# A change to a kernel

A Trainium2 kernel in raw Bass. Each change is traced through the code before it is run; then its result is given, and at the end why.

## The inputs

From the reference program:

~~~python
kernel_name = 'mk_xattn_seq_d1_seqx_r2_5eebc4'
~~~

The reference program's inputs, by name, type and shape:

~~~text
x: float32 [2, 2048, 512]
ctx_768: float32 [2, 77, 384]
mask_BxS2_if1: int32 [2, 77]
L0_xattn_Wq: float32 [512, 4096]
L0_xattn_Wk: float32 [384, 4096]
L0_xattn_Wv: float32 [384, 4096]
L0_xattn_Wo: float32 [4096, 512]
L0_xattn_gamma: float32 [512]
L0_xattn_beta: float32 [512]
~~~

## The kernel

This version passes the check below. Parts that the changes do not touch are left out, as marked.

~~~python
from contextlib import ExitStack
import concourse.bass as bass
from concourse import mybir
F32 = mybir.dt.float32
F32R = mybir.dt.float32r
I32 = mybir.dt.int32
ALU = mybir.AluOpType
ACT = mybir.ActivationFunctionType
AX_X = mybir.AxisListType.X
P = 128
BANK = 512
EPS = 1e-5
# ... lines 13 to 15 left out
class Shapes:
    def __init__(self, x_tiles, ctx_t, w_proj, w_out, mask):
# ... lines 18 to 21 left out
        self.toks = ctx_t.shape[2]
        self.batches, self.keys = mask.shape
        self.heads = w_proj.shape[0]
        self.dim = w_proj.shape[2] * P
        self.dim_t = self.dim // P
        self.row = self.heads * self.keys
        self.half = self.row // 2
        self.key_t = -(-self.row // P)
        self.per_batch = self.tiles // self.batches
        assert self.toks == self.batches * self.keys and self.half <= BANK and self.heads % 2 == 0
        assert 2 * self.toks <= BANK and self.model <= BANK and self.dim_t == self.model_t == 4
        assert self.batches == 2
    def key_rows(self, j):
        return min(P, self.row - j * P)
def transposes_during(s):
    plan, j = [], 0
    for h in range(s.heads + 1):
        ready = []
        while j < s.key_t and j * P + s.key_rows(j) <= s.keys * h:
            ready += [(j, b) for b in range(s.batches)]
# ... lines 42 to 44 left out
def build(nc, x_tiles, x_rows, ctx_t, wk, wq_t, wv, wo, mask, gamma, beta, out):
    s = Shapes(x_tiles, ctx_t, wk, wo, mask)
    T, H, USES = s.tiles, s.heads, 2 * s.heads
    W_RING, XT_RING, X_RING, OUT_RING = 3, 2, 3, 3
    CHUNK = 2
# ... lines 50 to 56 stand in the diff
    T1, T2, T4, T3 = range(4)
# ... lines 58 to 64 stand in the diff
    groups = [g for part in plan for g in part]
    group_no = {g: n for n, g in enumerate(groups)}
    with ExitStack() as stack:
        def sb(name, shape, dt=F32):
            return stack.enter_context(nc.sbuf_tensor(name, shape, dt))
        def sem(name):
            return stack.enter_context(nc.semaphore(name))
        ctx_sb = sb("ctx_sb", [P, s.ctx_t, s.toks])
        with ExitStack() as split:
            ctx_split = split.enter_context(nc.sbuf_tensor("ctx_split", [P, s.ctx_t, 2 * s.toks], F32R))
        t_lo1 = sb("t_lo1", [P, 3, KT, s.half], F32R)
# ... lines 76 to 78 left out
        mask_sb = sb("mask_sb", [P, s.toks], I32)
        mask_low = sb("mask_low", [P, s.toks])
# ... lines 81 to 84 left out
        with ExitStack() as late:
            def lt(name, shape, dt=F32):
                return late.enter_context(nc.sbuf_tensor(name, shape, dt))
            xo_lo0 = lt("xo_lo0", [P, 7, KT, P], F32R)
            x_sum = lt("x_sum", [P, 4, KT, P])
            xo_hi0 = lt("xo_hi0", [P, 7, KT, P], F32R)
            xo_lo1 = lt("xo_lo1", [P, 7, KT, P], F32R)
            lt("gap0", [P, 256])
            xo_hi1 = lt("xo_hi1", [P, 7, KT, P], F32R)
            lt("gap1", [P, 256])
            mask_bias = lt("mask_bias", [P, s.batches, s.half])
# ... lines 96 to 98 left out
        with ExitStack() as raw:
            w_proj_sb = [raw.enter_context(nc.sbuf_tensor(f"w_proj{n}", [P, s.dim_t, s.ctx_t, P], F32))
                         for n in range(W_RING)]
            w_out_sb = [raw.enter_context(nc.sbuf_tensor(f"w_out{n}", [P, s.model_t, s.dim_t, P], F32))
                        for n in range(W_RING)]
        w_proj_lo = [sb(f"w_proj_lo{n}", [P, s.dim_t, s.ctx_t, P], F32R) for n in range(W_RING)]
        w_out_lo = [sb(f"w_out_lo{n}", [P, s.model_t, s.dim_t, P], F32R) for n in range(W_RING)]
        with ExitStack() as values:
            v_t0 = values.enter_context(nc.sbuf_tensor("v_t0", [P, s.dim_t, s.toks], F32))
            values.enter_context(nc.sbuf_tensor("gap6", [P, s.dim_t, s.toks], F32))
            v_t = [v_t0, values.enter_context(nc.sbuf_tensor("v_t1", [P, s.dim_t, s.toks], F32))]
        kv_t = [sb(f"kv_t{n}", [P, s.dim_t, 2 * s.toks], F32R) for n in range(2)]
        with ExitStack() as spare:
# ... lines 112 to 123 stand in the diff
                         for n in range(2)]
        t_hi0 = sb("t_hi0", [P, 3, KT, s.half], F32R)
        t_lo0 = sb("t_lo0", [P, 3, KT, s.half], F32R)
        t_hi1 = sb("t_hi1", [P, 3, KT, s.half], F32R)
        t_hi, t_lo = [t_hi0, t_hi1], [t_lo0, t_lo1]
        c12 = sb("c12", [P, s.half])
        sb("gap2", [P, 288])
        prob1 = sb("prob1", [P, s.row])
        neg_max = [sb(f"neg_max{n}", [P, H]) for n in range(2)]
        sums = [sb(f"sums{n}", [P, H]) for n in range(2)]
        inv_sums = sb("inv_sums", [P, H])
# ... lines 135 to 138 left out
        with nc.sbuf_tensor("w_out_hi0", [P, s.model_t, s.dim_t, P], F32R) as w_out_hi0, \
                nc.sbuf_tensor("vw_t", [P, s.model_t, s.batches, s.row], F32) as vw_t:
            w_out_hi = [w_out_hi0, w_out_hi1]
        c2 = sb("c2", [P, s.row])
        u2_w2 = sb("u2_w2", [P, 2, s.half])
        u2, w2 = u2_w2[:, 0, :], u2_w2[:, 1, :]
# ... lines 145 to 151 stand in the diff
        centred = [sb(f"centred{n}", [P, s.model]) for n in range(2)]
        out_sb = [sb(f"out_sb{n}", [P, s.model]) for n in range(OUT_RING)]
        var_eps = [var_eps0, sb("var_eps1", [P, 1])]
        rstd = [rstd0, sb("rstd1", [P, 1])]
        stats_last = sb("stats_last", [P, 2, 6])
        pairs = [stack.enter_context(nc.psum_tensor(f"pair{n}", [P, 2, 512], F32)) for n in range(4)]
# ... lines 158 to 164 left out
        ps_proj = pairs[0:2]
        ps_outp = pairs[2:4]
        def ps_vw(h, b):
            return (ps_proj[1] if h < H - 1 else ps_proj[0] if h < H else ps_outp[1])[:, b, :]
        ld_ctx, ld_mask, ld_gamma, ld_beta = sem("ld_ctx"), sem("ld_mask"), sem("ld_gamma"), sem("ld_beta")
        ld_first = [sem(f"ld_first{n}") for n in range(s.dim_t)]
        ld_second = [sem(f"ld_second{n}") for n in range(s.dim_t)]
        ld_third = [sem(f"ld_third{n}") for n in range(2)]
        ld_w_proj = [sem(f"ld_w_proj{n}") for n in range(W_RING)]
        ld_w_out = [sem(f"ld_w_out{n}") for n in range(W_RING)]
        ld_xt = [sem(f"ld_xt{n}") for n in range(XT_RING)]
        ld_x = [sem(f"ld_x{n}") for n in range(X_RING)]
        stored = [sem(f"stored{n}") for n in range(OUT_RING)]
        stored_last = sem("stored_last")
        pe_proj, pe_outp, pe_vw = sem("pe_proj"), sem("pe_outp"), sem("pe_vw")
        pe_pt, pe_out = sem("pe_pt"), sem("pe_out")
        pe_last, pe_prod = sem("pe_last"), sem("pe_prod")
        act_ctx_hi, act_p_hi, act_o_hi = sem("act_ctx_hi"), sem("act_p_hi"), sem("act_o_hi")
        act_kv_hi, act_a_hi, act_vw_t, act_vw_hi = sem("act_kv_hi"), sem("act_a_hi"), sem("act_vw_t"), sem("act_vw_hi")
        act_exp, act_pt_hi = sem("act_exp"), sem("act_pt_hi")
        act_scaled, act_t_hi, act_xo_hi, act_s1 = sem("act_scaled"), sem("act_t_hi"), sem("act_xo_hi"), sem("act_s1")
        act_x = sem("act_x")
        act_exp_a, act_seed, pe_open = sem("act_exp_a"), sem("act_seed"), sem("pe_open")
        dve_mask, dve_ctx_lo, dve_o_lo = sem("dve_mask"), sem("dve_ctx_lo"), sem("dve_o_lo")
        dve_kv_lo, dve_rest = sem("dve_kv_lo"), sem("dve_rest")
        dve_a_lo, dve_vw_lo = sem("dve_a_lo"), sem("dve_vw_lo")
        dve_max, dve_inv, dve_prob = sem("dve_max"), sem("dve_inv"), sem("dve_prob")
# ... lines 192 to 202 stand in the diff
        def halves_of(t):
            return t.rearrange("p (a n) -> p a n", a=2)
        def use(n, ring):
            return DMA_INC * (n // ring + 1)
        def first(pair):
            return pair[:, :, 0:s.toks]
        def second(pair):
            return pair[:, :, s.toks:2 * s.toks]
        def by_batch(ap):
            return ap.rearrange("p m (b k) -> p m b k", b=s.batches)
# ... lines 213 to 216 left out
        def half_cols(w, half):
            return w[:, 2 * half:2 * half + 2, :, :]
        def block_of(chunk, tile, half):
            cols = slice(half * KT * P, (half + 1) * KT * P)
            return xt_in[chunk % XT_RING][:, tile, cols].rearrange("p (k q) -> p k q", q=P)
        def right(a, b, half, cols):
            return a[:, half * KT:(half + 1) * KT, b, cols * s.half:(cols + 1) * s.half]
        def t_at(t, a, n, b):
            return right(a, b, 0, 1) if n == T3 else t[b][:, n, :, :]
        def whole(u):
# ... lines 227 to 236 stand in the diff
            return kv_full[u] if u < FULL_OUT else v_t[u % 2][:, :, :]
        def nth_product(p, n):
            return PRODUCTS * p + n
        def s3_done(p):
            return nth_product(p, 5 if p < 2 else 4)
        def c11_done(p):
            return nth_product(p, 4 if p < 2 else 5)
        def use_w_out(u):
# ... lines 245 to 254 stand in the diff
            hi = [[right(a_hi, b, half, cols).bitcast(F32) for cols in range(2)] for half in range(2)]
            lo = [[right(a_lo, b, half, cols).bitcast(F32) for cols in range(2)] for half in range(2)]
            return [(y, hi[0][1], hi[0][0], ALU.subtract), (z, y, lo[0][1], ALU.add), (x, z, lo[0][0], ALU.subtract),
                    (z, hi[1][1], x, ALU.subtract), (y, z, lo[1][1], ALU.add),
                    (z, hi[1][0], y, ALU.subtract), (x, z, lo[1][0], ALU.add),
                    (z, hi[1][1], hi[0][1], ALU.subtract), (y, z, lo[1][1], ALU.add), (z, y, lo[0][1], ALU.subtract)]
# ... lines 261 to 269 stand in the diff
        block = stack.enter_context(nc.Block())
        @block.sync
        def _(sp):
            xt_v = x_tiles.rearrange("t p k q -> p t (k q)")
            x_v = x_rows.rearrange("(t p) n -> p t n", p=P)
            def load_xt(c):
                if c < XT_RING:
                    sp.wait_ge(act_t_hi, len(T_PARTS))
                    sp.wait_ge(dve_t_lo, len(T_PARTS))
# ... lines 279 to 282 left out
                sp.dma_start(xt_in[c % XT_RING][:, :, :], xt_v[:, CHUNK * c:CHUNK * (c + 1), :])\
# ... lines 284 to 289 left out
            def load_w_proj(u):
                src = (wk, wv)[u // H][u % H]
                if u >= W_RING:
                    sp.wait_ge(pe_proj, 2 * (u - W_RING + 1))
                if u == 0:
                    for m in range(1, s.dim_t, 2):
                        sp.dma_start(tile_cols(w_proj_sb[0], m), tile_cols(src, m)).then_inc(ld_first[m], DMA_INC)
                elif u == 1:
                    for m in range(1, s.dim_t, 2):
                        sp.dma_start(tile_cols(w_proj_sb[1], m), tile_cols(src, m)).then_inc(ld_second[m], DMA_INC)
                else:
                    sp.dma_start(w_proj_sb[u % W_RING][:, :, :, :], src).then_inc(ld_w_proj[u % W_RING], DMA_INC)
            def load_w_out(u):
                src = (wq_t, wo)[u // H][u % H]
                if u >= W_RING:
                    sp.wait_ge(pe_outp, 2 * (u - W_RING + 1))
                if u == 0:
                    for half in range(2):
                        sp.dma_start(half_cols(w_out_sb[0], half), half_cols(src, half)).then_inc(ld_third[half], DMA_INC)
                else:
                    sp.dma_start(w_out_sb[u % W_RING][:, :, :, :], src).then_inc(ld_w_out[u % W_RING], DMA_INC)
            sp.dma_start(ctx_sb[:, :, :], ctx_t).then_inc(ld_ctx, DMA_INC)
            load_w_proj(0)
            for u in range(USES):
                if u + 1 < USES:
# ... lines 315 to 323 left out
            sp.wait_ge(pe_outp, 2 * USES)
            for c in range(X_RING):
                load_x(c)
            for i in range(T + OUT_RING):
# ... lines 328 to 336 left out
                elif t >= 0:
# ... lines 338 to 346 left out
        def _(pe):
            def short_product(pair, bank, w_hi, w_lo, moving, m, tiles):
                steps = [(w, n, k) for k in range(tiles) for w, n in ((w_hi, 2 * s.toks), (w_lo, s.toks))]
# ... lines 350 to 353 left out
                return mm
            def full_product(pair, bank, w, moving, m, tiles):
                for k in range(tiles):
                    mm = pe.matmul(pair[:, bank, 0:s.toks], w[:, m, k, :], moving[:, k, 0:s.toks],
# ... lines 358 to 366 stand in the diff
            def project_full(u):
                for m in range(s.dim_t):
                    half = m // 2
                    if u < 2:
                        pe.wait_ge((ld_first, ld_second)[u][m], DMA_INC)
                    elif m == 0:
                        pe.wait_ge(ld_w_proj[u % W_RING], use_w_proj(u))
                    if m % 2 == 0 and u > 0:
                        wait_kv(u - 1, half)
                    if m == 2 and u > H + 1:
                        pe.wait_ge(dve_vw_lo, sum(len(part) for part in plan[:u - 1 - H]))
                    mm = full_product(ps_proj[half], m % 2, w_proj_sb[u % W_RING], ctx_sb, m, s.ctx_t)
                    if m % 2:
                        mm.then_inc(pe_proj, 1)
            def project(u):
                for m in range(s.dim_t):
# ... lines 383 to 387 left out
                    mm = short_product(ps_proj[half], m % 2, w_proj_hi[u % 2], w_proj_lo[u % W_RING],
# ... lines 389 to 391 left out
            def wait_out(u, half):
                if u < H:
                    pe.wait_ge(dve_a_lo, 2 * u + half + 1)
                elif whole_out(u):
                    pe.wait_ge(act_vw_t, 2 * (u - H) + half + 1)
                else:
                    pe.wait_ge(dve_vw_sum, summed_before(u) + half + 1)
            def out_product_full(u):
                wait_kv(u, 1)
                for m in range(s.model_t):
# ... lines 402 to 404 left out
                    elif m == 0:
                        pe.wait_ge(ld_w_out[u % W_RING], use_w_out(u))
                    if u > 0 and m % 2 == 0:
                        wait_out(u - 1, half)
                    mm = full_product(ps_outp[half], m % 2, w_out_sb[u % W_RING], value_of(u), m, s.dim_t)
# ... lines 410 to 413 left out
                    if m == 1 and u == USES - 1:
                        open_bank_a()
            def out_product(u):
                wait_kv(u, 1)
                for m in range(s.model_t):
# ... lines 419 to 425 stand in the diff
                    if m % 2:
                        mm.then_inc(pe_outp, 1)
                    if m == 2 and u >= H:
                        transpose_vw(u - H)
            def transpose_vw(h):
                for j, b in plan[h]:
                    n, rows = group_no[j, b], s.key_rows(j)
                    pe.wait_ge(act_vw_t, 2 * h)
                    pe.wait_ge(dve_vw_sum, summed_before(H + h))
# ... lines 435 to 438 left out
                    elif h == H - 1:
                        wait_kv(USES - 1, 0)
# ... lines 441 to 444 left out
            def product(p, bank, left, right_hi, right_lo, begin=True):
                hi, lo = xo_hi[p % 2], xo_lo[p % 2]
                passes = [(hi, right_hi), (hi, right_lo), (lo, right_hi)]
                for k in range(KT):
                    for n, (xs, r) in enumerate(passes):
                        mm = pe.matmul(bank[:, 0:s.half], xs[:, left, k, :], r[:, k, :],
                                       start=(begin and k == 0 and n == 0),
                                       stop=(k == KT - 1 and n == len(passes) - 1),
                                       skip_group_check=not begin)
                mm.then_inc(pe_prod, 1)
            def open_bank_a():
                wait_kv(USES - 1, 1)
                pe.wait_ge(dve_vw_lo, sum(len(part) for part in plan[:H - 1]))
                pe.matmul(bank_a[:, 0:s.half], ones[:, 0:P], ones[:, 0:s.half], start=True, stop=True)\
                  .then_inc(pe_open, 1)
            def first_products(p):
                b = batch_of(p)
                if p == 0:
                    pe.wait_ge(act_t_hi, len(T_PARTS))
                    pe.wait_ge(dve_t_lo, len(T_PARTS))
# ... lines 465 to 467 left out
                product(p, bank_a, A11, right(a_hi, b, 0, 0), right(a_lo, b, 0, 0), False)
# ... lines 469 to 472 left out
                product(p, bank_b, S2, t_at(t_hi, a_hi, T2, b), t_at(t_lo, a_lo, T2, b))
                if p == 0:
                    transpose_vw(H)
                    pe.wait_ge(dve_vw_lo, sum(len(part) for part in plan[:H]))
                product(p, bank_d, S1, t_at(t_hi, a_hi, T1, b), t_at(t_lo, a_lo, T1, b))
            def product_on_a(p):
                b = batch_of(p)
                pe.wait_ge(act_s1, p + 1)
                product(p, bank_a, A12, right(a_hi, b, 1, 0), right(a_lo, b, 1, 0), False)
            def product_s3(p):
# ... lines 483 to 486 left out
                product(p, bank_b, S3, t_at(t_hi, a_hi, T3, b), t_at(t_lo, a_lo, T3, b))
# ... lines 488 to 503 left out
            def out_rows(i):
# ... lines 505 to 508 left out
                hi, lo = pt_hi[i % 2], pt_lo[i % 2]
# ... lines 510 to 516 left out
            def last_out_rows():
# ... lines 518 to 520 left out
                hi, lo = pt_hi[LAST % 2], pt_lo[LAST % 2]
# ... lines 522 to 574 left out
        def _(act):
            for w, ld, to in ((wk[0], ld_first, w_proj_sb[0]), (wk[1], ld_second, w_proj_sb[1])):
                for m in range(0, s.dim_t, 2):
                    act.dma_start(tile_cols(to, m), tile_cols(w, m)).then_inc(ld[m], DMA_INC)
            act.dma_start(mask_sb[:, :], mask.rearrange("b k -> (b k)").partition_broadcast(P)).then_inc(ld_mask, DMA_INC)
            def round_ctx():
                act.wait_ge(ld_ctx, DMA_INC)
                act.activation(ctx_split[:, :, 0:s.toks], ctx_sb[:, :, :], ACT.Copy).then_inc(act_ctx_hi, 1)
            def round_w_proj(u):
                act.wait_ge(ld_w_proj[u % W_RING], use_w_proj(u))
                if u >= FULL_PROJ + 2:
                    act.wait_ge(pe_proj, 2 * (u - 1))
                for half in range(2):
                    act.activation(half_cols(w_proj_hi[u % 2], half), half_cols(w_proj_sb[u % W_RING], half),
                                   ACT.Copy).then_inc(act_p_hi, 1)
            def round_w_out(u):
                act.wait_ge(ld_w_out[u % W_RING], use_w_out(u))
                if u > FULL_OUT:
                    act.wait_ge(pe_outp, 2 * (u - 1))
                for half in range(2):
                    act.activation(half_cols(w_out_hi[u % 2], half), half_cols(w_out_sb[u % W_RING], half),
                                   ACT.Copy).then_inc(act_o_hi, 1)
            def round_kv(u):
                if u >= 2:
                    act.wait_ge(pe_outp, 2 * (u - 1))
                to = value_of(u) if whole_out(u) else kv_t[u % 2]
                for half in range(2):
                    act.wait_ge(pe_proj, 2 * u + half + 1)
                    act.activation(to[:, 2 * half:2 * half + 2, 0:s.toks], first(ps_proj[half]),
                                   ACT.Copy, scale=kv_scale[u]).then_inc(act_kv_hi, 1)
            def take_out_product(u, half):
                act.wait_ge(pe_outp, 2 * u + half + 1)
                to, done = (a_hi, act_a_hi) if u < H else (vw_t, act_vw_t)
                act.activation(head_cols(to, half, u % H), by_batch(first(ps_outp[half])), ACT.Copy).then_inc(done, 1)
            def split_vw(h):
                for j, b in plan[h]:
                    rows = s.key_rows(j)
                    act.wait_ge(pe_vw, group_no[j, b] + 1)
                    if rows < P:
                        act.wait_ge(dve_pad, 2 * s.batches)
                    act.activation(vw_hi[0:rows, b, j, :], ps_vw(h, b)[0:rows, 0:s.model], ACT.Copy)\
                       .then_inc(act_vw_hi, 1)
            def seed(p):
                if p == 0:
                    act.wait_ge(pe_open, 1)
                    act.wait_ge(dve_rows, s.batches)
                else:
                    act.wait_ge(act_exp_a, p)
                act.activation(bank_a[:, 0:s.half], mask_bias[:, batch_of(p), :], ACT.Copy).then_inc(act_seed, 1)
# ... lines 624 to 637 left out
            def exps_second(p):
                i = 2 * p + 1
                act.wait_ge(dve_max, i + 1)
                for h in range(H):
                    cols = slice(h * s.keys, (h + 1) * s.keys)
                    e = act.activation(prob[i % 2][:, cols], c2[:, cols], ACT.Exp,
# ... lines 644 to 650 stand in the diff
                act.wait_ge(ld_xt[c % XT_RING], use(c, XT_RING))
                if p >= 2:
                    act.wait_ge(pe_prod, PRODUCTS * (p - 1))
                elif p == 1:
                    act.wait_ge(pe_outp, 2 * (USES - 2))
                else:
                    act.wait_ge(pe_proj, 2 * (USES - 1))
                act.activation(xo_hi[p % 2][:, A11:A12 + 1, :, :],
                               xt_in[c % XT_RING][:, 0, :].rearrange("p (b k q) -> p b k q", b=2, q=P),
                               ACT.Copy).then_inc(act_xo_hi, 1)
                act.activation(xo_hi[p % 2][:, A22, :, :], block_of(c, 1, 1), ACT.Copy).then_inc(act_xo_hi, 1)
            def round_sums(p):
                act.wait_ge(pool_sum, 4 * p + 2)
                act.activation(xo_hi[p % 2][:, S1:S2 + 1, :, :], x_sum[:, 0:2, :, :], ACT.Copy).then_inc(act_xo_hi, 1)
                act.wait_ge(pool_sum, 4 * p + 4)
                act.activation(xo_hi[p % 2][:, S3:S4 + 1, :, :], x_sum[:, 2:4, :, :], ACT.Copy).then_inc(act_xo_hi, 1)
            def copy_s1(p):
# ... lines 668 to 670 left out
                act.activation(s1[:, :], bank_a[:, 0:s.half], ACT.Copy).then_inc(act_s1, 1)
            def split_pt(i):
# ... lines 673 to 675 left out
                act.activation(pt_hi[i % 2][:, :, :], pt_blocks, ACT.Copy).then_inc(act_pt_hi, 1)
            def scale(i):
# ... lines 678 to 680 left out
                act.activation(c, c, ACT.Copy, scale=rstd[i % 2][:, 0:1]).then_inc(act_scaled, 1)
            def scale_first_half(i):
# ... lines 683 to 685 left out
                act.activation(c, c, ACT.Copy, scale=rstd[i % 2][:, 0:1]).then_inc(act_scaled, 1)
            def last_x():
# ... lines 688 to 691 left out
                act.activation(last_ab, halves_of(x_in[c % X_RING][:, LAST % CHUNK, :]), ACT.Copy).then_inc(act_x, 1)
            round_ctx()
            round_kv(0)
            for u in range(USES):
                if u + 1 < USES:
                    round_kv(u + 1)
# ... lines 698 to 710 stand in the diff
                elif u == USES - 1:
                    round_blocks(1)
                take_out_product(u, 0)
                if u == USES - 1:
# ... lines 715 to 724 stand in the diff
            split_vw(H)
            exps_first(0)
            copy_s1(1)
            exps_second(0)
# ... lines 729 to 759 left out
        def _(dve):
            for v in (vw_hi, vw_lo):
                for b in range(s.batches):
                    dve.memset(v[PAD_FROM:P, b, s.key_t - 1, :].bitcast(F32), 0.0).then_inc(dve_pad, 1)
            def split_ctx():
                dve.wait_ge(act_ctx_hi, 1)
                dve.tensor_tensor(ctx_split[:, :, s.toks:2 * s.toks], ctx_sb[:, :, :],
                                  ctx_split[:, :, 0:s.toks].bitcast(F32), ALU.subtract).then_inc(dve_ctx_lo, 1)
            def bias_of_mask():
                dve.wait_ge(ld_mask, DMA_INC)
                dve.tensor_scalar(mask_low[:, :], mask_sb[:, :], 0.0, HALF_LOWEST, ALU.is_equal, ALU.mult)\
# ... lines 771 to 776 stand in the diff
                       .then_inc(dve_o_lo, 1)
            rests = [0]
            def next_rest():
                rests[0] += 1
                return rest[rests[0] % 2]
            def split_kv(u):
                for half in range(2):
                    tiles = kv_t[u % 2][:, 2 * half:2 * half + 2, :]
                    dve.wait_ge(act_kv_hi, 2 * u + half + 1)
                    if whole(u):
                        dve.scalar_tensor_tensor(out=tiles[:, :, s.toks:2 * s.toks], in0=first(ps_proj[half]),
                                                 scalar=kv_scale[u], in1=tiles[:, :, 0:s.toks].bitcast(F32),
                                                 op0=ALU.mult, op1=ALU.subtract).then_inc(dve_kv_lo, 1)
                        continue
                    r = next_rest()
                    dve.scalar_tensor_tensor(out=r[:, :, :], in0=first(ps_proj[half]), scalar=kv_scale[u],
                                             in1=tiles[:, :, 0:s.toks].bitcast(F32), op0=ALU.mult,
                                             op1=ALU.subtract).then_inc(dve_rest, 1)
                    dve.wait_ge(dve_rest, rests[0])
# ... lines 796 to 806 stand in the diff
                    dve.wait_ge(act_a_hi, 2 * u + half + 1)
                    dve.tensor_tensor(head_cols(a_lo, half, u), by_batch(first(pair)),
                                      head_cols(a_hi, half, u).bitcast(F32), ALU.subtract).then_inc(dve_a_lo, 1)
                else:
                    r = by_batch(next_rest()[:, :, :])
                    dve.wait_ge(act_a_hi, 2 * u + half + 1)
                    dve.tensor_tensor(r, by_batch(first(pair)), head_cols(a_hi, half, u).bitcast(F32), ALU.subtract)\
                       .then_inc(dve_rest, 1)
                    dve.wait_ge(dve_rest, rests[0])
                    dve.tensor_tensor(head_cols(a_lo, half, u), by_batch(second(pair)), r, ALU.add)\
                       .then_inc(dve_a_lo, 1)
            def add_out_product(u, half):
                cols = head_cols(vw_t, half, u - H)
                dve.wait_ge(act_vw_t, 2 * (u - H) + half + 1)
                dve.tensor_tensor(cols, by_batch(second(ps_outp[half])), cols, ALU.add).then_inc(dve_vw_sum, 1)
            def split_vw(h, batches=range(s.batches)):
                for j, b in plan[h]:
                    if b not in batches:
                        continue
                    rows = s.key_rows(j)
                    dve.wait_ge(act_vw_hi, group_no[j, b] + 1)
                    if rows < P:
                        dve.wait_ge(dve_pad, 2 * s.batches)
                    dve.tensor_tensor(vw_lo[0:rows, b, j, :], ps_vw(h, b)[0:rows, 0:s.model],
                                      vw_hi[0:rows, b, j, :].bitcast(F32), ALU.subtract).then_inc(dve_vw_lo, 1)
            def bias_rows():
                dve.wait_ge(pe_outp, 2 * (USES - 1))
                dve.wait_ge(dve_mask, 1)
                for b in range(s.batches):
# ... lines 836 to 855 stand in the diff
                                  t_at(t_hi, a_hi, n, b).bitcast(F32), ALU.subtract).then_inc(dve_t_lo, 1)
            def combine_first(p):
                add_u2(p)
                add_w2(p)
            def add_u2(p):
                dve.wait_ge(pe_prod, PRODUCTS * p + 2)
                dve.wait_ge(act_s1, p + 1)
                if p > 0:
                    dve.wait_ge(dve_comb, COMBINED * p)
                dve.tensor_tensor(u2, bank_b[:, 0:s.half], s1[:, :], ALU.add).then_inc(dve_comb, 1)
            def add_w2(p):
                dve.wait_ge(pe_prod, PRODUCTS * p + 3)
                dve.wait_ge(dve_comb, COMBINED * p + 1)
                dve.tensor_tensor(w2, bank_d[:, 0:s.half], u2, ALU.add).then_inc(dve_comb, 1)
            def combine_c22(p):
# ... lines 871 to 874 left out
                dve.tensor_tensor(c2[:, s.half:s.row], bank_b[:, 0:s.half], w2, ALU.add).then_inc(dve_comb, 1)
            def max_of(to, src, heads):
                return dve.tensor_reduce(to, src.rearrange("p (h k) -> p h k", h=heads), AX_X, ALU.max, negate=True)
# ... lines 878 to 883 left out
            def combine_c12(p):
                a = 2 * p
                dve.wait_ge(pe_prod, PRODUCTS * p + 6)
                dve.tensor_tensor(c12[:, :], bank_d[:, 0:s.half], w2, ALU.add).then_inc(dve_comb, 1)
                dve.wait_ge(dve_comb, COMBINED * p + 4)
                max_of(neg_max[a % 2][:, H // 2:H], c12[:, :], H // 2).then_inc(dve_max, 1)
            def combine_c21(p):
                a = 2 * p
                dve.wait_ge(pe_prod, PRODUCTS * p + 7)
                dve.tensor_tensor(c2[:, 0:s.half], bank_b[:, 0:s.half], u2, ALU.add).then_inc(dve_comb, 1)
# ... lines 894 to 906 left out
            def split_pt(i):
                dve.wait_ge(act_pt_hi, i + 1)
                dve.tensor_tensor(pt_lo[i % 2][:, :, :], pt_blocks, pt_hi[i % 2][:, :, :].bitcast(F32),
                                  ALU.subtract).then_inc(dve_pt_lo, 1)
            def residual(i):
# ... lines 912 to 918 left out
                dve.tensor_tensor(y, ps_out[:, i % 2, 0:s.model], x_in[c % X_RING][:, i % CHUNK, :], ALU.add)\
# ... lines 920 to 931 left out
            def add_eps(i):
# ... lines 933 to 936 left out
                dve.tensor_scalar(var_eps[i % 2][:, :], mv[:, 1:2], EPS, None, ALU.add).then_inc(dve_ve, 1)
            def centre(i, y):
# ... lines 939 to 941 left out
                dve.scalar_tensor_tensor(out=centred[i % 2][:, :], in0=y, scalar=mv[:, 0:1], in1=gamma_sb[:, :],
                                         op0=ALU.subtract, op1=ALU.mult).then_inc(dve_centred, 1)
            def finish(i, cols):
                last = i % OUT_RING
                dve.wait_ge(pool_rstd, i + 1)
                dve.wait_ge(dve_centred, i + 1)
                dve.wait_ge(stored[last], DMA_INC * (i // OUT_RING))
                dve.scalar_tensor_tensor(out=out_sb[last][:, cols], in0=centred[i % 2][:, cols],
                                         scalar=rstd[i % 2][:, 0:1], in1=beta_sb[:, cols], op0=ALU.mult,
                                         op1=ALU.add).then_inc(dve_last, 1)
# ... lines 952 to 954 left out
            def last_centre():
# ... lines 956 to 960 left out
                dve.scalar_tensor_tensor(out=halves_of(centred[LAST % 2][:, :]), in0=last_ab, scalar=mv[:, 0:1],
                                         in1=halves_of(gamma_sb[:, :]), op0=ALU.subtract, op1=ALU.mult)\
                   .then_inc(dve_centred, 1)
            split_ctx()
            bias_of_mask()
# ... lines 966 to 1010 stand in the diff
            max_c11(0)
            combine_c22(0)
            combine_c12(0)
            combine_c21(0)
# ... lines 1015 to 1065 left out
        def _(pool):
# ... lines 1067 to 1077 left out
            def shift(i):
# ... lines 1079 to 1081 left out
                pool.tensor_tensor(out_sb[i % OUT_RING][:, :], centred[i % 2][:, :], beta_sb[:, :], ALU.add)\
                    .then_inc(pool_out, 1)
            def shift_first_half(i):
                pool.wait_ge(act_scaled, i + 1)
                pool.wait_ge(stored[i % OUT_RING], DMA_INC * (i // OUT_RING))
                pool.tensor_tensor(out_sb[i % OUT_RING][:, 0:COLS], centred[i % 2][:, 0:COLS], beta_sb[:, 0:COLS],
                                   ALU.add).then_inc(pool_out, 1)
            def block_sums(p):
# ... lines 1090 to 1094 left out
                if p == 0:
                    pool.wait_ge(pe_proj, 2 * (USES - 2))
# ... lines 1097 to 1099 left out
                pool.tensor_tensor(sum1, a21, a22, ALU.add).then_inc(pool_sum, 1)
                pool.wait_ge(pool_sum, 4 * p + 1)
                pool.tensor_tensor(sum2, sum1, a11, ALU.subtract).then_inc(pool_sum, 1)
                pool.tensor_tensor(sum3, a11, a21, ALU.subtract).then_inc(pool_sum, 1)
                pool.wait_ge(pool_sum, 4 * p + 2)
                pool.tensor_tensor(sum4, a12, sum2, ALU.subtract).then_inc(pool_sum, 1)
            def split_block(p, block, count, rounded):
# ... lines 1107 to 1109 left out
                elif p == 1:
                    pool.wait_ge(pe_outp, 2 * USES)
                else:
                    pool.wait_ge(pe_proj, 2 * USES)
                pool.wait_ge(act_xo_hi, SPLITS * p + rounded)
                src = xt_in[c % XT_RING][:, 0, :].rearrange("p (b k q) -> p b k q", b=2, q=P) if count == 2 \
                    else block_of(c, 1, 1).unsqueeze(1)
                blocks = slice(block, block + count)
                pool.tensor_tensor(xo_lo[p % 2][:, blocks, :, :], src, xo_hi[p % 2][:, blocks, :, :].bitcast(F32),
                                   ALU.subtract).then_inc(pool_xo_lo, 1)
            def split_sums(p, block, rounded):
                pool.wait_ge(act_xo_hi, SPLITS * p + rounded)
# ... lines 1122 to 1133 stand in the diff
            split_sums(0, S3, 4)
            split_block(0, A22, 1, 2)
            pool.wait_ge(ld_beta, DMA_INC)
            for p in range(NPAIRS):
                a = 2 * p
# ... lines 1139 to 1154 left out
            for i in range(T - 4, T):
# ... lines 1156 to 1158 left out
                elif i < LAST:
                    shift_first_half(i)
def kernel(x, ctx_768, mask_BxS2_if1, L0_xattn_Wq, L0_xattn_Wk, L0_xattn_Wv, L0_xattn_Wo, L0_xattn_gamma,
# ... lines 1162 to 1165 left out
    batches, queries, model = x.shape
    _, keys, ctx_width = ctx_768.shape
# ... lines 1168 to 1176 left out
    arrays = {
        "x_tiles": x.reshape(batches * queries // P, P, model // P, P).transpose(0, 3, 2, 1),
        "x_rows": x.reshape(batches * queries, model),
        "ctx_t": ctx.reshape(batches * keys, ctx_width // P, P).transpose(2, 1, 0),
# ... lines 1181 to 1192 left out
    out = nc.dram_tensor("out", (batches * queries, model), F32, kind="ExternalOutput").ap()
    build(nc, out=out, **aps)
    result = run_bass_kernel_spmd(nc, [arrays], core_ids=[0])
    return result.results[0]["out"].reshape(batches, queries, model)
~~~

## The check

Each version is built for the chip and then run in the instruction-level simulator with its race detector on. The run must end, and the outputs must be finite and agree with the reference within bounds. A version can fail by a data race, a semaphore race, a deadlock, NaN or inf, wrong values, a read of memory that it has not written, or a refusal by the build. The simulator fills memory that was never written with NaN and refuses most reads of bytes that still belong to an earlier tile. The race detector takes semaphore waits and drains, with what follows from them, as order. Queue order serves between TensorE's matmuls and transposes, except in the row-tile case below; on another engine it does not order a compute instruction's write after an earlier compute instruction's read, whatever the distance. It also counts as data races, when nothing orders them, two engines on one PSUM bank and 32-partition quadrant, reads included; two matmuls from different row tiles of one tiling mode into one bank and quadrant; and two Pool instructions in which different Q7 cores both read or both write the same 16 partitions, the cores being counted from each operand's start partition. A wait on an engine's compute instruction covers its earlier compute instructions. Most reads of SBUF or PSUM bytes last written under another tensor's name are refused, padding included.

## Change 1, to the kernel above

~~~diff
--- before.py
+++ after.py
@@ -50,7 +50,8 @@
     CHUNKS = T // CHUNK
     WARM_UP = 8
     FULL_PROJ, FULL_OUT = 3, 2
-    SPLIT_VALUES = (H, *range(H + 4, USES - 1))
+    SPLIT_VALUES = range(H, USES - 1)
+    POOL_HALVES = ((H + 1, 0), (H + 1, 1), (H + 2, 0), (H + 2, 1), (H + 3, 1))
     FROM_FULL = H + 2
     NPAIRS = T // 2
     A11, A12, A22, S1, S2, S3, S4 = range(7)
@@ -58,7 +59,7 @@
     PRODUCTS, SPLITS, COMBINED = 7, 4, 5
     KT = s.model_t // 2
     T_STEPS = {T1: 3, T2: 5, T4: 7, T3: 10}
-    T_PARTS = [(n, b) for n in (T1, T2, T4, T3) for b in range(s.batches)]
+    T_PARTS = [(n, b) for b in range(s.batches) for n in (T1, T2, T4, T3)]
     t_no = {part: n + 1 for n, part in enumerate(T_PARTS)}
     assert CHUNK == 2 and s.per_batch % 2 == 0
     plan = transposes_during(s)
@@ -112,12 +113,15 @@
             t_tmp3 = spare.enter_context(nc.sbuf_tensor("t_tmp3", [P, KT, s.half], F32))
         rest = [sb(f"rest{n}", [P, 2, s.toks]) for n in range(2)]
         with ExitStack() as spare:
-            t_tmp4 = [spare.enter_context(nc.sbuf_tensor(f"t_tmp4_{b}", [P, KT, s.half], F32)) for b in range(s.batches)]
+            kv_full1 = spare.enter_context(nc.sbuf_tensor("kv_full1", [P, s.dim_t, s.toks], F32))
         w_out_hi1 = sb("w_out_hi1", [P, s.model_t, s.dim_t, P], F32R)
         a_hi = sb("a_hi", [P, s.model_t, s.batches, s.row], F32R)
         a_lo = sb("a_lo", [P, s.model_t, s.batches, s.row], F32R)
         vw_hi = sb("vw_hi", [P, s.batches, s.key_t, s.model], F32R)
         vw_lo = sb("vw_lo", [P, s.batches, s.key_t, s.model], F32R)
+        with ExitStack() as spare:
+            t_tmp_x = [spare.enter_context(nc.sbuf_tensor(f"t_tmp_x{b}", [P, KT, s.half], F32)) for b in range(s.batches)]
+            t_tmp_z = [spare.enter_context(nc.sbuf_tensor(f"t_tmp_z{b}", [P, KT, s.half], F32)) for b in range(s.batches)]
         xt_in = [sb(f"xt_in{n}", [P, CHUNK, s.model]) for n in range(XT_RING)]
         with ExitStack() as early:
             w_proj_hi = [early.enter_context(nc.sbuf_tensor(f"w_proj_hi{n}", [P, s.dim_t, s.ctx_t, P], F32R))
@@ -145,7 +149,7 @@
         prob = [sb("prob0", [P, s.row]), prob1]
         assert s.dim_t * s.toks == s.row
         kv_full = [prob1[:, :].rearrange("p (m k) -> p m k", m=s.dim_t),
-                   t_tmp4[0][:, :, :].rearrange("p a n -> p (a n)").rearrange("p (m k) -> p m k", m=s.dim_t)]
+                   kv_full1[:, :, :]]
         pt_hi = [sb(f"pt_hi{n}", [P, s.key_t, P], F32R) for n in range(2)]
         pt_lo = [sb(f"pt_lo{n}", [P, s.key_t, P], F32R) for n in range(2)]
         sb("gap5", [P, s.model])
@@ -192,11 +196,12 @@
         dve_pt_lo, dve_resid, dve_stats, dve_mv = sem("dve_pt_lo"), sem("dve_resid"), sem("dve_stats"), sem("dve_mv")
         dve_ve, dve_rows, dve_t, dve_t_lo = sem("dve_ve"), sem("dve_rows"), sem("dve_t"), sem("dve_t_lo")
         dve_comb, dve_half_max = sem("dve_comb"), sem("dve_half_max")
-        dve_vw_sum, dve_kv_sum = sem("dve_vw_sum"), sem("dve_kv_sum")
+        dve_vw_sum = sem("dve_vw_sum")
         dve_centred, dve_pad, dve_last = sem("dve_centred"), sem("dve_pad"), sem("dve_last")
         pool_const, pool_p_lo = sem("pool_const"), sem("pool_p_lo")
         pool_rstd, pool_out = sem("pool_rstd"), sem("pool_out")
         pool_sum, pool_xo_lo = sem("pool_sum"), sem("pool_xo_lo")
+        pool_o_lo, pool_t = sem("pool_o_lo"), sem("pool_t")
         LAST = T - 1
         COLS = s.model // 2
         last_ab = ps_scores[0][:, :, 0:COLS]
@@ -227,10 +232,11 @@
             return u < FULL_PROJ or u >= FROM_FULL
         def whole_out(u):
             return u < FULL_OUT or (u >= H and u not in SPLIT_VALUES)
-        def summed_kv(u):
-            return whole_out(u) and not whole(u)
         def split_before(u):
             return sum(not whole_out(v) for v in range(u))
+        def rests_before(u, half, by_pool):
+            return sum(((v, n) in POOL_HALVES) == by_pool for v in range(u + 1) if not whole_out(v)
+                       for n in range(2) if (v, n) < (u, half))
         def summed_before(u):
             return 2 * sum(not whole_out(v) for v in range(H, u))
         def value_of(u):
@@ -245,10 +251,8 @@
             return use(u - (W_RING if u % W_RING == 0 else 0), W_RING)
         def use_w_proj(u):
             return use(u - (W_RING if u % W_RING < 2 else 0), W_RING)
-        def row_of(t):
-            return t.rearrange("p a n -> p (a n)")[:, 0:s.row].rearrange("p (k n) -> p k n", k=KT)
-        t_tmp = [[row_of(xt_in[0][:, :, :]), prob1[:, :].rearrange("p (k n) -> p k n", k=KT), t_tmp4[0][:, :, :]],
-                 [row_of(xt_in[1][:, :, :]), t_tmp3[:, :, :], t_tmp4[1][:, :, :]]]
+        t_tmp = [[t_tmp_x[0][:, :, :], prob1[:, :].rearrange("p (k n) -> p k n", k=KT), t_tmp_z[0][:, :, :]],
+                 [t_tmp_x[1][:, :, :], t_tmp3[:, :, :], t_tmp_z[1][:, :, :]]]
         T_IN = {T1: 0, T2: 1, T4: 0, T3: 2}
         def right_steps(b):
             x, y, z = t_tmp[b]
@@ -261,9 +265,8 @@
         t_steps = [right_steps(b) for b in range(s.batches)]
         def steps_of(n):
             return range(T_STEPS[n - 1] if n else 0, T_STEPS[n])
-        def t_done(n, b):
-            ahead = [part for part in T_PARTS if t_no[part] <= t_no[n, b]]
-            return sum(len(steps_of(m)) for m, _ in ahead)
+        def t_done(n):
+            return T_STEPS[n]
         def batch_of(p):
             return 2 * p // s.per_batch
         kv_scale = [float(s.dim) ** -0.5] * H + [1.0] * H
@@ -358,9 +361,7 @@
                                    start=(k == 0), stop=(k == tiles - 1))
                 return mm
             def wait_kv(u, half):
-                if summed_kv(u):
-                    pe.wait_ge(dve_kv_sum, 2 * sum(summed_kv(v) for v in range(u)) + half + 1)
-                elif whole_out(u):
+                if whole_out(u):
                     pe.wait_ge(act_kv_hi, 2 * u + half + 1)
                 else:
                     pe.wait_ge(dve_kv_lo, 2 * split_before(u) + half + 1)
@@ -419,7 +420,10 @@
                     half = m // 2
                     if m % 2 == 0:
                         pe.wait_ge(act_o_hi, 2 * split_before(u) + half + 1)
-                        pe.wait_ge(dve_o_lo, 2 * split_before(u) + half + 1)
+                        if (u, half) in POOL_HALVES:
+                            pe.wait_ge(pool_o_lo, rests_before(u, half, True) + 1)
+                        else:
+                            pe.wait_ge(dve_o_lo, rests_before(u, half, False) + 1)
                         wait_out(u - 1, half)
                     mm = short_product(ps_outp[half], m % 2, w_out_hi[u % 2], w_out_lo[u % W_RING],
                                        kv_t[u % 2], m, s.dim_t)
@@ -644,7 +648,10 @@
                                        bias=neg_max[i % 2][:, h:h + 1], accum_out=sums[i % 2][:, h:h + 1])
                 e.then_inc(act_exp, 1)
             def round_t(n, b):
-                act.wait_ge(dve_t, t_done(n, b))
+                if b == 0:
+                    act.wait_ge(dve_t, t_done(n))
+                else:
+                    act.wait_ge(pool_t, t_done(n))
                 act.activation(t_at(t_hi, a_hi, n, b), t_tmp[b][T_IN[n]], ACT.Copy).then_inc(act_t_hi, 1)
             def round_blocks(p):
                 c = p
@@ -698,13 +705,14 @@
                 if u + 2 < USES and not whole(u + 2):
                     round_w_proj(u + 2)
                 if u == H + 1:
-                    for part in T_PARTS[:4]:
-                        round_t(*part)
+                    round_t(T1, 0)
                 elif u == H + 2:
-                    for part in T_PARTS[4:6]:
-                        round_t(*part)
+                    round_t(T4, 0)
                 elif u == H + 3:
-                    round_t(T3, 1)
+                    round_t(T3, 0)
+                    round_t(T1, 1)
+                elif u == H + 4:
+                    round_t(T4, 1)
                 if u == USES - 2:
                     round_blocks(0)
                     round_sums(0)
@@ -715,10 +723,14 @@
                     seed(0)
                 if u >= H:
                     split_vw(u - H)
-                if u == H + 2:
-                    round_t(T3, 0)
                 if u + 1 < USES and not whole_out(u + 1):
                     round_w_out(u + 1)
+                if u == H + 1:
+                    round_t(T2, 0)
+                elif u == H + 3:
+                    round_t(T2, 1)
+                elif u == H + 4:
+                    round_t(T3, 1)
                 take_out_product(u, 1)
             copy_s1(0)
             round_sums(1)
@@ -771,6 +783,8 @@
                    .then_inc(dve_mask, 1)
             def split_w_out(u):
                 for half in range(2):
+                    if (u, half) in POOL_HALVES:
+                        continue
                     dve.wait_ge(act_o_hi, 2 * split_before(u) + half + 1)
                     dve.tensor_tensor(half_cols(w_out_lo[u % W_RING], half), half_cols(w_out_sb[u % W_RING], half),
                                       half_cols(w_out_hi[u % 2], half).bitcast(F32), ALU.subtract)\
@@ -796,11 +810,6 @@
                     dve.scalar_tensor_tensor(out=tiles[:, :, s.toks:2 * s.toks], in0=second(ps_proj[half]),
                                              scalar=kv_scale[u], in1=r[:, :, :], op0=ALU.mult, op1=ALU.add)\
                        .then_inc(dve_kv_lo, 1)
-            def add_kv(u):
-                for half in range(2):
-                    values = value_of(u)[:, 2 * half:2 * half + 2, :]
-                    dve.wait_ge(act_kv_hi, 2 * u + half + 1)
-                    dve.tensor_tensor(values, second(ps_proj[half]), values, ALU.add).then_inc(dve_kv_sum, 1)
             def take_out_product(u, half):
                 pair = ps_outp[half]
                 if u < FULL_OUT:
@@ -836,20 +845,18 @@
                     low = mask_low[:, b * s.keys:(b + 1) * s.keys].unsqueeze(1).to_broadcast([P, H // 2, s.keys])
                     dve.tensor_tensor(mask_bias[:, b, :].rearrange("p (h k) -> p h k", h=H // 2), low, low, ALU.add)\
                        .then_inc(dve_rows, 1)
-            def right_sum(n, b):
+            def right_sum(n):
                 if n == T1:
                     dve.wait_ge(dve_a_lo, 2 * H)
                 elif n in (T4, T3):
-                    before = (T1 if n == T4 else T2, b)
+                    before = (T1 if n == T4 else T2, 0)
                     dve.wait_ge(act_t_hi, t_no[before])
                     dve.wait_ge(dve_t_lo, t_no[before])
-                done = t_done(n, b) - len(steps_of(n))
                 for k in steps_of(n):
-                    to, x, y, op = t_steps[b][k]
-                    if done:
-                        dve.wait_ge(dve_t, done)
+                    to, x, y, op = t_steps[0][k]
+                    if k:
+                        dve.wait_ge(dve_t, k)
                     dve.tensor_tensor(to, x, y, op).then_inc(dve_t, 1)
-                    done += 1
             def split_t(n, b):
                 dve.wait_ge(act_t_hi, t_no[n, b])
                 dve.tensor_tensor(t_at(t_lo, a_lo, n, b), t_tmp[b][T_IN[n]],
@@ -966,45 +973,43 @@
             for u in range(USES):
                 if u + 1 < USES and not whole_out(u + 1):
                     split_kv(u + 1)
-                elif u + 1 < USES and summed_kv(u + 1):
-                    add_kv(u + 1)
-                if u == H:
-                    right_sum(T1, 0)
                 if u < H:
                     take_out_product(u, 0)
                     if not whole_out(u + 1):
                         split_w_out(u + 1)
                     take_out_product(u, 1)
                     continue
-                if u == H + 2:
-                    split_t(T2, 0)
-                    split_t(T2, 1)
-                    right_sum(T3, 0)
+                if u == H + 1:
+                    split_t(T1, 0)
+                    right_sum(T4)
+                elif u == H + 2:
+                    split_t(T4, 0)
+                elif u == H + 3:
+                    split_t(T3, 0)
+                    split_t(T1, 1)
+                elif u == H + 4:
+                    split_t(T4, 1)
                 if not whole_out(u):
                     add_out_product(u, 0)
+                if u == H:
+                    right_sum(T1)
+                elif u == H + 1:
+                    split_t(T2, 0)
                 if u == USES - 1:
                     bias_rows()
                 split_vw(u - H)
                 if u + 1 < USES and not whole_out(u + 1):
                     split_w_out(u + 1)
+                if u == H + 3:
+                    split_t(T2, 1)
+                elif u == H + 4:
+                    split_t(T3, 1)
                 if not whole_out(u):
                     add_out_product(u, 1)
                 if u == H:
-                    right_sum(T1, 1)
-                    right_sum(T2, 0)
-                    right_sum(T2, 1)
+                    right_sum(T2)
                 elif u == H + 1:
-                    split_t(T1, 0)
-                    split_t(T1, 1)
-                    right_sum(T4, 0)
-                    right_sum(T4, 1)
-                elif u == H + 2:
-                    split_t(T4, 0)
-                    split_t(T4, 1)
-                    right_sum(T3, 1)
-                elif u == H + 3:
-                    split_t(T3, 0)
-                    split_t(T3, 1)
+                    right_sum(T3)
             add_u2(0)
             split_vw(H, [0])
             add_w2(0)
@@ -1122,12 +1127,39 @@
                 blocks, at = slice(block, block + 2), block - S1
                 pool.tensor_tensor(xo_lo[p % 2][:, blocks, :, :], x_sum[:, at:at + 2, :, :],
                                    xo_hi[p % 2][:, blocks, :, :].bitcast(F32), ALU.subtract).then_inc(pool_xo_lo, 1)
+            def split_w_out(u):
+                for half in range(2):
+                    if (u, half) in POOL_HALVES:
+                        pool.wait_ge(act_o_hi, 2 * split_before(u) + half + 1)
+                        pool.tensor_tensor(half_cols(w_out_lo[u % W_RING], half), half_cols(w_out_sb[u % W_RING], half),
+                                           half_cols(w_out_hi[u % 2], half).bitcast(F32), ALU.subtract)\
+                            .then_inc(pool_o_lo, 1)
+            def right_sum(n):
+                if n == T1:
+                    pool.wait_ge(dve_a_lo, 2 * H)
+                    pool.wait_ge(dve_kv_lo, 2 * split_before(FROM_FULL))
+                elif n in (T4, T3):
+                    before = (T1 if n == T4 else T2, 1)
+                    pool.wait_ge(act_t_hi, t_no[before])
+                    pool.wait_ge(dve_t_lo, t_no[before])
+                for k in steps_of(n):
+                    to, x, y, op = t_steps[1][k]
+                    if k:
+                        pool.wait_ge(pool_t, k)
+                    pool.tensor_tensor(to, x, y, op).then_inc(pool_t, 1)
             for u in range(FULL_PROJ, FROM_FULL):
                 for half in range(2):
                     pool.wait_ge(act_p_hi, 2 * (u - FULL_PROJ) + half + 1)
                     pool.tensor_tensor(half_cols(w_proj_lo[u % W_RING], half), half_cols(w_proj_sb[u % W_RING], half),
                                        half_cols(w_proj_hi[u % 2], half).bitcast(F32), ALU.subtract)\
                         .then_inc(pool_p_lo, 1)
+            split_w_out(H + 1)
+            split_w_out(H + 2)
+            right_sum(T1)
+            split_w_out(H + 3)
+            right_sum(T2)
+            right_sum(T4)
+            right_sum(T3)
             block_sums(0)
             split_block(0, A11, 2, 1)
             split_sums(0, S1, 3)
~~~

### Trace

1. Hunks, in order.
- `SPLIT_VALUES` becomes H..USES-2; `POOL_HALVES` is new.
- `T_PARTS` becomes batch-major, so `t_no` is renumbered.
- `t_tmp4` is replaced by `kv_full1`; `t_tmp_x`, `t_tmp_z` are allocated in a released scope just before `xt_in`.
- `kv_full[1]` is `kv_full1`.
- `dve_kv_sum` goes; `pool_o_lo`, `pool_t` are added.
- `summed_kv` goes; `rests_before` is added.
- `t_tmp` x and z move to the new tensors.
- `t_done(n)` is `T_STEPS[n]`.
- `wait_kv` loses a branch.
- `out_product` waits on `pool_o_lo` or `dve_o_lo`.
- `round_t` waits on `dve_t` or `pool_t`; ScalarE's calls move.
- DVE `split_w_out` skips Pool halves; `add_kv` goes; `right_sum` covers batch 0 only; the schedule moves.
- Pool gains `split_w_out` and `right_sum` for batch 1.

2. Numbers. `s.dim_t * s.toks == s.row` gives 4·2·keys = H·keys, so H = 8, USES = 16, FROM_FULL = 10. `whole_out` is now true for u = 0, 1, 15 only. `POOL_HALVES` = (9,0), (9,1), (10,0), (10,1), (11,1). New `t_no`: batch 0 T1, T2, T4, T3 = 1..4; batch 1 = 5..8.

3. Removal of `add_kv`. `summed_kv(u)` needs `whole_out` and not `whole`; u = 0, 1 are below FULL_PROJ and 15 ≥ 10, so the set is empty. DVE `split_kv` runs for u = 2..14, and `dve_kv_lo` ends use u at 2(u−2)+2, matching `2 * split_before(u) + half + 1`.

4. `act_t_hi` order. ScalarE issues u=9: T1b0, T2b0; u=10: T4b0; u=11: T3b0, T1b1, T2b1; u=12: T4b1, T3b1. That is 1..8 as in `t_no`. DVE `split_t` runs u=9: T1b0, T2b0; u=10: T4b0; u=11: T3b0, T1b1, T2b1; u=12: T4b1, T3b1, so `dve_t_lo` counts alike. `dve_t`: T1 (u=8, 3), T2 (u=8, 5), T4 (u=9, 7), T3 (u=9, 10); `wait_ge(dve_t, k)` chains each step. Pool repeats T1, T2, T4, T3 on `pool_t`.

5. Reuse within the steps. T1's result is x (step 2), rewritten at step 6 in T4, which waits `act_t_hi` and `dve_t_lo` at T1's number. T2's result is y (step 4), rewritten at step 8 in T3, behind T2's numbers. T4's x is not rewritten by T3. T3's split writes `a_hi`/`a_lo` block (0,1) of batch b after `t_done(T3)` = 10, when all steps of that batch have finished.

6. `rests_before`. DVE halves in order: u=2..8 give 14, then (11,0) is 15, (12,0) is 16. `rests_before(11,0,False)+1` = 15, and (12,0) gives 15+1 = 16. Pool: (9,0)=1, (9,1)=2, (10,0)=3, (10,1)=4, (11,1)=5; the formula for (11,1) gives 4+1 = 5. Counts agree.

7. Pool's `w_out_lo[u % 3]` write against TensorE's read at u−3: it waits `act_o_hi`, and `round_w_out` waits `pe_outp ≥ 2(u−1)`, covering use u−2. `w_out_hi[u % 2]` is rewritten at u+2 behind `pe_outp ≥ 2(u+1)`, which follows `pool_o_lo`. `load_w_out(u+3)` waits `pe_outp ≥ 2(u+1)` likewise. All operands are SBUF from partition 0, and the existing `w_proj_lo` subtract has the same form.

8. Can the streams cycle? Pool order: `w_proj_lo` to u=9, split 9, split 10, T1, split 11, T2, T4, T3.
- `round_w_out(10)` at ScalarE u=9 follows `round_t(T1,0)` (`dve_t` 3, DVE u=8) and precedes `round_t(T2,0)` (5, end of DVE u=8). Both are met.
- DVE u=9: `split_t(T2,0)` needs ScalarE past `split_vw(1)` and `round_w_out(10)` (`pe_outp` 18). These need TensorE's `transpose_vw(1)`, which waits `dve_vw_sum` ≥ 2, made at DVE u=8.
- ScalarE u=11 `round_t(T1,1)` needs `pool_t` 3; Pool T1 needs only split 10, `dve_a_lo` 16, `dve_kv_lo` 16. `round_w_out(11)` was issued at u=10, so Pool split 11 and T2 proceed before `round_t(T2,1)`.
- Pool T4 needs `dve_t_lo` 5 (DVE u=11 start, after `split_kv(12)`, whose `round_kv(12)` opens ScalarE u=11). Pool T3 needs 6, made at DVE u=11 before `add_out_product(11,1)`.
- ScalarE u=12 `round_t(T3,1)` precedes `take_out_product(12,1)`, with its Pool inputs from u=11.
No cycle appears.

9. Aliasing of the temporaries. Each is KT·half·4 = 2·4·keys·4 = 32·keys bytes; with half ≤ 512, keys ≤ 128. The four span 128·keys bytes from the start of `xt_in[0]`; `xt_in` holds 2 × CHUNK·model·4 = 2 × 4096 = 8192 bytes at model = 512. For keys > 64 (77 is usual: 4 × 2464 = 9856) the tail of `t_tmp_z1`, bytes 7392..9856, overlaps `w_proj_hi0`, allocated next at 8192. The `xt_in` overlap is covered by `load_xt` waiting `act_t_hi` and `dve_t_lo` at 8.

10. Is `t_tmp_z1` ordered against `w_proj_hi0`? Its last use is `project(8)` (u % 2 = 0) and Pool's own `w_proj_lo` split. The first z write is Pool step 1, behind `dve_kv_lo ≥ 2 * split_before(10)` = 16, which follows `split_kv(9)`, hence `pe_proj` 20. TensorE's reads are covered, and Pool's read is covered because `project(8)` consumes that `w_proj_lo`; the `pool_p_lo` wait sits in omitted lines 383–387. `round_w_proj` stops at u=9. The scope `early` is released, so `t_hi0` (3·32·keys bytes) is the next tensor at that same address, 8192.

11. So `t_tmp_z1` also overlaps the first 1664 bytes of `t_hi0`, slot T1 of batch 0 (`t[b][:, n]`, n = 0, bytes 0..2464), assuming released scopes reuse addresses from the same pointer, as the `early` and `spare` idiom indicates. `round_t(T1,0)` writes that slot at ScalarE u=9; DVE `split_t(T1,0)` reads it; TensorE reads it much later in `product(p, bank_d, S1, t_at(t_hi, a_hi, T1, b), ...)`. Pool writes z1 at steps 1, 3, 5, 7, 9.

12. Order of the two writers. `round_t(T1,0)` waits `dve_t` 3 and earlier ScalarE waits, none derived from `pool_t`. Pool step 1 comes after `split_w_out(10)`, which waits `act_o_hi` at 2·8+1 = 17, incremented by `round_w_out(10)`; that is issued after `round_t(T1,0)` on ScalarE and so covers it. The two writes are ordered, `t_hi0` first.

13. DVE's read of `t_hi0` in `split_t(T1,0)` against Pool's write of z1. Pool waits `dve_kv_lo` 16 (`split_kv(9)`, DVE u=8) and `dve_a_lo` 16, both earlier than DVE u=9. Through ScalarE: `round_w_out(10)` follows `take_out_product(9,0)` (`pe_outp` 19) and `split_vw(1)`. `out_product(9)` waits `dve_kv_lo` 16 and `dve_vw_sum` up to 2, all DVE u=8. TensorE's `project_full(10)` waits `dve_vw_lo` for `plan[:1]`, also u=8; `project_full(11)` at m=2 waits `plan[:2]`, but `plan[0]` is empty, and `round_kv(11)` lies at ScalarE u=10, after `round_w_out(10)`. Nothing printed orders DVE's u=9 read before Pool's write: a write-after-read race, if the overlap exists.

14. Weighing. Counts and wait cycles close. The exposure is the overlap of step 11, resting on keys > 64; the added `dve_kv_lo` wait in Pool's T1 fits an overlap with `w_proj_hi0`, though omitted lines may shift the layout. With it, Pool's step 1 write is unordered with `split_t(T1,0)`, met first; later TensorE's read of `t_hi0`, last written as `t_tmp_z1`, would be refused. The forecast is a data race, with the stale-name read second.

Verdict before the run: it fails with a data race (chance of passing: 22 in 100).

### Result

The version failed with a data race.

~~~text
RaceCondition: Single-core race (core 0)
WRITE(t_tmp_z1) without proper synchronization with prior op READ(t_hi0) which is DVE instruction #88, but this WRITE is only synchronized with DVE instructions through #82.
Prior Instruction I-4098 : DVE TensorTensor wait:S[act_t_hi]>=1 out=[dt.float32r@t_lo0_set:[[1848, 128], [1, 616]]] in=[dt.float32@t_tmp_x0_set:[[616, 128], [1, 616]], dt.float32@t_hi0_set:[[1848, 128], [1, 616]]] op=AluOpType.subtract  update:S[dve_t_lo]++1
Current Instruction I-5267 :  PL TensorTensor wait:S[pool_t]>=1 out=[dt.float32@t_tmp_z1_set:[[616, 128], [1, 616]]] in=[dt.float32@t_tmp3_set:[[616, 128], [1, 616]], dt.float32@a_lo_set+924:[[4928, 128], [1232, 2], [1, 308]]] op=AluOpType.add  update:S[pool_t]++1
~~~

## Trying a fix

Steps 9, 11 and 13 found it: with half 308, Pool's WRITE(t_tmp_z1) at I-5267 lands in `t_hi0`, unordered with DVE's read #88, I-4098. A wait would still leave `t_hi0` clobbered; `t_tmp_z1` needs other bytes, such as `vw_lo` blocks 2 and 3, idle until later.

~~~diff
--- before.py
+++ after.py
@@ -119,8 +119,11 @@
         a_lo = sb("a_lo", [P, s.model_t, s.batches, s.row], F32R)
         vw_hi = sb("vw_hi", [P, s.batches, s.key_t, s.model], F32R)
+        with ExitStack() as spare:
+            spare.enter_context(nc.sbuf_tensor("gap_z1", [P, 2, s.model], F32))
+            t_tmp_z1 = spare.enter_context(nc.sbuf_tensor("t_tmp_z1", [P, KT, s.half], F32))
         vw_lo = sb("vw_lo", [P, s.batches, s.key_t, s.model], F32R)
         with ExitStack() as spare:
             t_tmp_x = [spare.enter_context(nc.sbuf_tensor(f"t_tmp_x{b}", [P, KT, s.half], F32)) for b in range(s.batches)]
-            t_tmp_z = [spare.enter_context(nc.sbuf_tensor(f"t_tmp_z{b}", [P, KT, s.half], F32)) for b in range(s.batches)]
+            t_tmp_z = [spare.enter_context(nc.sbuf_tensor("t_tmp_z0", [P, KT, s.half], F32)), t_tmp_z1]
         xt_in = [sb(f"xt_in{n}", [P, CHUNK, s.model]) for n in range(XT_RING)]
         with ExitStack() as early:
~~~

The three temporaries left take 7392 of the 8192 bytes of `xt_in`. `t_tmp_z1` takes bytes 4096 to 6560 of `vw_lo`, clear of the pads; their first `vw_lo` write, likely at u=13, follows `dve_vw_sum` 10 and so `split_t(T3, 1)`. No lasting space is added. The main risk is a left-out line: the plan's spacing, or a wait in `load_xt` that now closes a cycle. Chance of passing: 77 in 100.

The patched version passed the check.

The run confirms that `t_tmp_z1` on batch 0's blocks 2 and 3 of `vw_lo` passes; the patched version was not run on a chip. The u=13 in the forecast leaned on left-out lines. The patch cures the fault: the two tensors no longer share bytes, and no wait is added. Nothing of the change is given up.

## Why change 1 failed

The rule comes from the check: across engines, only semaphore waits and drains, with what follows from them, order a write after an earlier read of the same bytes. In the passing kernel z was `t_tmp4`, allocated just before `w_out_hi1` and on its bytes, away from `t_hi0`, so no such order against the reads of `t_hi0` was needed.

A chip would be harmed: Pool's z write follows `round_t(T1, 0)` and overwrites rounded values that `product(p, bank_d, S1, ...)` reads later, so a wait alone would not help (not run).

The trace in hindsight. Steps 11 and 13 decided it. Step 8 has one false link, without effect on its outcome: with keys = 77 the first 128 key rows are not ready at h = 1, so `plan[1]` is empty, and the loops of `split_vw(1)` and `transpose_vw(1)` wait for nothing. The `dve_vw_lo` waits that step 13 lists for `plan[:1]` and `plan[:2]` are likewise for 0, which only widens the gap it found. Step 9 guessed keys = 77, and step 11 assumed that released scopes reuse addresses; the message's element counts and its race between the two names bear out 77 keys and the reuse. Step 10 rested on an omitted `pool_p_lo` wait. Step 14's forecast, a race first and the stale-name read second, is settled for the race. Its second fault, TensorE reading `t_hi0` last written as `t_tmp_z1`, cannot arise in the patched version, where `t_tmp_z1` no longer lies there.

To carry over. When a change adds temporaries in a released allocation scope, add up their bytes and list every tensor that shares those addresses, in scopes released earlier or allocated afterwards, including those behind further released scopes. The shared bytes of each must be dead, or not yet written, for the whole time the temporary is in use, and the order must hold on both sides of that time. Other bytes of the same tensor may be in use, as the pads of `vw_lo` are in the patch.
